# A change to a kernel

A Trainium2 kernel in raw Bass for eight cores. Each change is traced through the code before it is run; then its result is given, and at the end why.

## The inputs

From the reference program:

~~~python
kernel_name = 'mk_adj_resnorm_d1_adj_r2_348090'
_drawn_inputs = setup_inputs
def setup_inputs(seed: int=0):
    np.random.seed(seed)
    _w = jnp.asarray
    def _rec_inputs():
        import jax
        import jax.numpy as jnp
        _gk = jax.random.key(seed)
        x = -9.806e-05 + 1 * jax.random.normal(jax.random.fold_in(_gk, 1), (8192, 128), jnp.float32)
        _w = (1.0 + jnp.arange(8192, dtype=jnp.float32)) ** (-0.5)
        _w = _w / _w.mean()
        _pij = jnp.clip(0.00195312 * _w[:, None] * _w[None, :], 0.0, 1.0)
        _a = jax.random.uniform(jax.random.fold_in(_gk, 2), (8192, 8192)) < _pij
        _a = jnp.logical_or(_a, jnp.eye(8192, dtype=bool))
        _af = _a.astype(jnp.float32)
        adj = _af
        return (x, adj)
    x, adj = _rec_inputs()
    def _L0_gnn_setup():
        import jax, jax.numpy as jnp
        import numpy as np
        N, F_IN, HEADS, F_OUT = (2048, 128, 4, 32)
        DENSITY = 0.05
        key = jax.random.key(seed)
        k_x, k_adj, k_w, k_as, k_ad, k_b = jax.random.split(key, 6)
        x = jax.random.normal(k_x, (N, F_IN), dtype=jnp.float32)
        adj = (jax.random.uniform(k_adj, (N, N)) < DENSITY).astype(jnp.float32)
        adj = jnp.maximum(adj, jnp.eye(N, dtype=jnp.float32))
        weight = jax.random.normal(k_w, (HEADS * F_OUT, F_IN), dtype=jnp.float32) * 0.1
        att_src = jax.random.normal(k_as, (1, HEADS, F_OUT), dtype=jnp.float32) * 0.1
        att_dst = jax.random.normal(k_ad, (1, HEADS, F_OUT), dtype=jnp.float32) * 0.1
        bias = jax.random.normal(k_b, (HEADS * F_OUT,), dtype=jnp.float32) * 0.1
        return {'x': x, 'adj_matrix': adj, 'weight': weight, 'att_src': att_src, 'att_dst': att_dst, 'bias': bias}
    _L0_gnn_all = _L0_gnn_setup()
    _L0_gnn_in = {k: v for k, v in _L0_gnn_all.items() if k in ('weight', 'att_src', 'att_dst', 'bias')}
    del _L0_gnn_all
    return {'x': x, 'adj': adj, 'L0_gnn_weight': _L0_gnn_in['weight'], 'L0_gnn_att_src': _L0_gnn_in['att_src'], 'L0_gnn_att_dst': _L0_gnn_in['att_dst'], 'L0_gnn_bias': _L0_gnn_in['bias']}
def setup_inputs(seed=0):
    import zlib
    import numpy as np
    out = dict(_drawn_inputs(seed))
    spreads = {}
    factors = {}
    for name, (base, spread) in spreads.items():
        noise = np.random.default_rng([zlib.crc32(name.encode()), seed]).standard_normal(out[name].shape)
        drawn = base * np.exp(spread * noise) if base else spread * noise
        out[name] = jnp.asarray(drawn.astype(out[name].dtype))
    for name, factor in factors.items():
        out[name] = (out[name] * factor).astype(out[name].dtype)
    return out
~~~

## The kernel

This version passes the check below.

~~~python
from contextlib import ExitStack
import numpy as np
import concourse.bass as bass
from concourse import mybir
ALU = mybir.AluOpType
ACT = mybir.ActivationFunctionType
AX = mybir.AxisListType
F32 = mybir.dt.float32
I32 = mybir.dt.int32
F16 = mybir.dt.float16
BF16 = mybir.dt.bfloat16
F8 = mybir.dt.float8e4
P = 128
NCORES = 8
STEEP = 2.0 ** 30
FEATURE_SCALE = 2.0 ** 15
LEAK = 0.2
EPS = 1e-5
RING = 8
ROUND = 1
CHUNK = 8
PIECE = 8
VALS = 3
EARLY_STEPS = 4
HIGH_LAG = 1
LOW_LAG = 2
PART = 2
LAST_BY_TILE = 2
CUT = 2.0 ** -6
GROUPS = ((0, 1), (1, 2), (2, 4), (4, 8))
PE_ORDER = "p0 d0 d1 d2 d3 s0 s1 s2 s3 s4 p1 s5 s6 s7 p2 p3 t p4 b p5 p6 p7".split()
ACT_ORDER = "S p0 d0 d1 d2 d3 c0 p1 c1 p2 c2 p3 E e0 p4 p5 e1 h0 p6 h1 p7 q e2 h2 e3 S c3 h3".split()
DVE_ORDER = ("l0 l1 l2 t0 l3 f0 f1 l4 f2 f3 l5 l6 c0 l7 c1 c2 a f4 k0 k1 b t1 f5 g f6 t2 w0 r1 m0 m1 w1 r2 m2 x0 t3 r3 x1 x2 "
             "w2 c3 m3 w3 k2 k3 x3 f7").split()
ROW_HEADS = (3, 2, 1, 0)
EARLY_ROUNDS = 4
AHEAD = 2
BY_POOL = (2, 3)
ACT_HEADS = (2, 3, 2, 3, 3, 2, 3, 3)
FIRST_HEADS = (2, 2, 1, 2, 2, 2, 2, 1)
def gat_resnorm(nc, xT, x_own, adj, w_nat_in, w_t_in, att_src, att_dst, bias, out):
    K, N = xT.shape
    ND = x_own.shape[0]
    HEADS, FO = att_src.shape[1], att_src.shape[2]
    HF = HEADS * FO
    EXT = HF + 2 * HEADS
    NT, DT = N // P, ND // P
    NR, NCH, NPIECE = NT // ROUND, NT // CHUNK, 2 * NT // PIECE
    V = FO + 1
    HALF = 2 * V
    SPAN = 2 * HALF
    MERGED, LAST = HEADS - 1, HEADS - 1
    SHARED = MERGED * V
    FIRST_KIND = SHARED + HALF
    SECOND_KIND = FIRST_KIND + SHARED
    SUMS = SECOND_KIND + FIRST_KIND
    BANK = 512
    PER_BANK = BANK // EXT
    NH = ND // BANK
    NPART = DT // PART
    assert K == P and HF == P and ND == CHUNK * P and HEADS == 4 and SUMS <= BANK and DT == 8 and 2 * FIRST_KIND <= BANK
    assert NCH == 8 and HEADS * NT <= 256 and EXT <= 136
    assert RING == NCH and NT % RING == 0 and RING % ROUND == 0 and LAST_BY_TILE <= RING
    with ExitStack() as ctx:
        def sb(name, shape, dt=F32):
            return ctx.enter_context(nc.sbuf_tensor(name, shape, dt))
        def sem(name):
            return ctx.enter_context(nc.semaphore(name))
        ps = ctx.enter_context(nc.psum_tensor("ps", [P, DT, BANK], F32))
        feat = sb("feat", [P, NT, HEADS, SPAN], F16)
        x_cols = sb("x_cols", [P, NCH, ND])
        masks = sb("masks", [P, RING, HEADS, ND], F8)
        hs = sb("hs", [P, NT, EXT])
        d_rows = sb("d_rows", [P, HEADS, ND])
        val = sb("val", [P, VALS, PIECE * HF])
        s_all = sb("s_all", [P, NT, HEADS])
        wgt = sb("wgt", [P, 2, NT, HEADS])
        wgt_n = sb("wgt_n", [P, 2, NT, HEADS])
        w_s16 = sb("w_s16", [P, HEADS], BF16)
        w_abs = sb("w_abs", [P, HF + HEADS])
        x_max = sb("x_max", [P, NCH])
        size_w = sb("size_w", [P, HEADS])
        slack_w = sb("slack_w", [P, HEADS])
        ref_s = sb("ref_s", [P, HEADS])
        d_rel = sb("d_rel", [P, DT, HEADS])
        q_own = sb("q_own", [P, DT, HEADS + 1])
        part_max = sb("part_max", [P, HEADS + 1])
        row_max = sb("row_max", [HEADS + 1, 1])
        diag_max = sb("diag_max", [HEADS + 1, HEADS + 1])
        glob = sb("glob", [P, HEADS + 1])
        head_size = sb("head_size", [P, HEADS])
        inv_size = sb("inv_size", [P, HEADS])
        ident = sb("ident", [P, P])
        ones = sb("ones", [P, P])
        head_mask = sb("head_mask", [P, HEADS])
        w_nat = sb("w_nat", [P, K])
        att = sb("att", [P, 2])
        att_cols = sb("att_cols", [P, 8])
        w_ext = sb("w_ext", [P, EXT])
        w_rep = sb("w_rep", [P, HEADS, P])
        xb = sb("xb", [P, DT, HF])
        bias_rows = sb("bias_rows", [P, HF])
        inv_den = sb("inv_den", [P, DT, HEADS])
        stats = sb("stats", [P, DT, 6])
        mean_var = sb("mean_var", [P, DT, 2])
        var_eps = sb("var_eps", [P, DT])
        rstd = sb("rstd", [P, DT])
        minus_half = sb("minus_half", [P, DT])
        minus_mean = sb("minus_mean", [P, DT])
        shift = sb("shift", [P, DT])
        a_f8 = x_cols[:, :, :].bitcast(F8).rearrange("p c (j n) -> p (c j) n", n=ND)
        a_words = a_f8.bitcast(I32)
        m_words = masks[:, :, :, :].bitcast(I32)
        x16 = x_cols[:, :, :].bitcast(BF16).rearrange("p c (n k) -> p c n k", k=2)[:, :, :, 1]
        h_of = hs[:, :, 0:HF].rearrange("p t (h f) -> p t h f", h=HEADS)
        s_of = hs[:, :, HF:HF + HEADS]
        d_of = hs[:, 0:DT, HF + HEADS:EXT]
        wgt_s = w_rep[:, :, :].rearrange("p h (a b) -> p (h a b)", a=1).rearrange("p (k t h) -> p k t h", k=2, h=HEADS)
        hs_flat = hs[:, :, :].rearrange("p t k -> p (t k)")
        first_kind = ps[:, :, 0:FIRST_KIND].rearrange("p t (h v) -> p t h v", h=HEADS + 1)
        wanted = ps[:, :, FIRST_KIND:SECOND_KIND]
        second_kind = ps[:, :, SECOND_KIND:SUMS]
        both_kinds = ps[:, :, 0:2 * FIRST_KIND].rearrange("p t (q c) -> p t q c", q=2)
        y = hs_flat[:, 0:DT * HF].rearrange("p (t k) -> p t k", t=DT)
        main_rows = hs_flat[:, DT * HF:DT * (HF + FIRST_KIND)].rearrange("p (t k) -> p t k", t=DT)
        main = main_rows.rearrange("p t (h v) -> p t h v", h=HEADS + 1)
        by_level = feat[:, :, :, :].rearrange("p t h (l k v) -> p t l k h v", l=2, k=2)
        by_kind = feat[:, :, :, :].rearrange("p t h (l k v) -> p l k t h v", l=2, k=2)
        rough = ps[:, 7, 0:HEADS * NT]
        att_psum = ps[:, 7, 0:2 * HEADS]
        w_sums = ps[:, 6, 0:HF + HEADS]
        max_rows = ps[0:HEADS + 1, 6, 0:P]
        max_all = ps[:, 6, P:P + HEADS + 1]
        w_in = sem("w_in")
        att_in = sem("att_in")
        x_in = [sem(f"x_in{c}") for c in range(NCH)]
        own_in = sem("own_in")
        consts = sem("consts")
        w_psum = sem("w_psum")
        w_ready = sem("w_ready")
        att_ready = sem("att_ready")
        rel_ready = sem("rel_ready")
        d_rel_ready = sem("d_rel_ready")
        q_ready = sem("q_ready")
        proj_psum = sem("proj_psum")
        hs_copied = sem("hs_copied")
        d_psum = sem("d_psum")
        d_copied = sem("d_copied")
        x_maxed = sem("x_maxed")
        rough_psum = sem("rough_psum")
        s_ready = sem("s_ready")
        prep = sem("prep")
        max_psum = sem("max_psum")
        exps = sem("exps")
        wgt_ready = sem("wgt_ready")
        val_ready = sem("val_ready")
        high_done = sem("high_done")
        rest_done = sem("rest_done")
        den_done = sem("den_done")
        den_step = sem("den_step")
        den_by_pool = sem("den_by_pool")
        adj_in = [sem(f"adj_in{r}") for r in range(RING // ROUND)]
        cmp_s = sem("cmp_s")
        cmp_v = sem("cmp_v")
        left_out = sem("left_out")
        masks_ready = sem("masks_ready")
        tile_used = sem("tile_used")
        sums_done = sem("sums_done")
        epi = sem("epi")
        xb_ready = sem("xb_ready")
        mv_ready = sem("mv_ready")
        rstd_step = sem("rstd_step")
        shift_ready = sem("shift_ready")
        norm_by_scalar = sem("norm_by_scalar")
        norm_by_vector = sem("norm_by_vector")
        stored = sem("stored")
        def group_of(jt):
            return next(g for g, (first, end) in enumerate(GROUPS) if first * CHUNK <= jt < end * CHUNK)
        def act_heads(i):
            return FIRST_HEADS[i] if i < len(FIRST_HEADS) else ACT_HEADS[i % len(ACT_HEADS)]
        def by_scalar(i):
            return sum(act_heads(j) > 0 for j in range(i + 1))
        def rows_needed(h):
            return (ROW_HEADS.index(h) + 1) * NH
        def part(k):
            return slice(k * PART, (k + 1) * PART)
        def piece(n):
            return slice(n // 2 * PIECE, (n // 2 + 1) * PIECE), n % 2, val[:, n % VALS, :].rearrange(
                "p (t h f) -> p t h f", t=PIECE, h=HEADS)
        def columns(tiles, level, kind):
            first = level * HALF + kind * V
            return feat[:, tiles, :, first:first + FO]
        def pieces_at(i):
            n = i // 4 + 2
            return (n,) if i >= 8 and i % 4 == 0 and n < NPIECE else ()
        block = ctx.enter_context(nc.Block())
        @block.sync
        def _(sp):
            sp.dma_start(w_nat[:, :], w_nat_in).then_inc(w_in, 16)
            sp.dma_start(w_ext[:, 0:HF], w_t_in).then_inc(w_in, 16)
            for c in range(NCH):
                sp.dma_start(x_cols[:, c, :], xT[:, c * CHUNK * P:(c + 1) * CHUNK * P]).then_inc(x_in[c], 16)
            sp.wait_ge(tile_used, RING)
            sp.dma_start(xb[:, :, :], x_own.rearrange("(t p) k -> p t k", p=P)).then_inc(own_in, 16)
            sp.dma_start(bias_rows[:, :], bias.rearrange("(a n) -> a n", a=1).to_broadcast([P, HF])).then_inc(own_in, 16)
            for k in range(NPART):
                if k < NPART - 1:
                    sp.wait_ge(norm_by_scalar, k + 1)
                else:
                    sp.wait_ge(norm_by_vector, 1)
                sp.dma_start(out[k * PART * P:(k + 1) * PART * P, :].rearrange("(t p) k -> p t k", p=P),
                             y[:, part(k), :]).then_inc(stored, 16)
            sp.wait_ge(stored, 16 * NPART)
        @block.gpsimd
        def _(gp):
            gp.memset(ident[:, :], 0.0).then_inc(consts, 1)
            gp.memset(head_mask[:, :], 0.0).then_inc(consts, 1)
            gp.memset(ones[:, :], 1.0).then_inc(consts, 1)
            gp.memset(minus_half[:, :], -0.5).then_inc(consts, 1)
            gp.wait_ge(consts, 4)
            gp.affine_select(out=head_mask[:, :], in_=head_mask[:, :], compare_op=ALU.is_gt, fill=1.0,
                             base=0, pattern=[[FO, HEADS]], channel_multiplier=-1).then_inc(consts, 1)
            gp.affine_select(out=ident[:, :], in_=ident[:, :], compare_op=ALU.not_equal, fill=1.0,
                             base=0, pattern=[[-1, P]], channel_multiplier=1).then_inc(consts, 1)
            gp.wait_ge(consts, 6)
            gp.affine_select(out=head_mask[:, :], in_=head_mask[:, :], compare_op=ALU.is_gt, fill=0.0,
                             base=FO, pattern=[[FO, HEADS]], channel_multiplier=-1).then_inc(consts, 1)
            def load_edges(r):
                slot = r * ROUND % RING
                if r < RING // ROUND:
                    c = slot // (RING // 2)
                    gp.wait_ge(proj_psum, c + 1)
                    gp.wait_ge(x_maxed, c + 1)
                    gp.wait_ge(rough_psum, c + 1)
                    if r == 0:
                        gp.wait_ge(d_psum, HEADS * NH)
                    if r >= AHEAD:
                        gp.wait_ge(adj_in[r - AHEAD], 16)
                else:
                    gp.wait_ge(tile_used, (r + 1) * ROUND - RING)
                gp.dma_start(a_f8[:, slot:slot + ROUND, :],
                             adj[r * ROUND * P:(r + 1) * ROUND * P, :].rearrange("(j p) n -> p j n", p=P)
                             ).then_inc(adj_in[slot // ROUND], 16)
            for r in range(RING // ROUND):
                load_edges(r)
            for k, g in enumerate(BY_POOL):
                tiles = slice(GROUPS[g][0] * CHUNK, GROUPS[g][1] * CHUNK)
                last = by_kind[:, :, :, tiles, :, FO]
                gp.wait_ge(exps, g + 1)
                for kind in range(2):
                    op = gp.tensor_scalar(wgt_s[:, kind, tiles, :], wgt[:, kind, tiles, :], FEATURE_SCALE, 1.0, ALU.mult, ALU.mult)
                op.then_inc(den_step, 1)
                gp.wait_ge(den_step, 2 * k + 1)
                for kind in range(2):
                    op = gp.tensor_copy(last[:, 0, kind, :, :], wgt_s[:, kind, tiles, :])
                op.then_inc(den_step, 1)
                gp.wait_ge(den_step, 2 * k + 2)
                for kind in range(2):
                    op = gp.tensor_tensor(last[:, 1, kind, :, :], wgt_s[:, kind, tiles, :], last[:, 0, kind, :, :], ALU.subtract)
                op.then_inc(den_by_pool, 1)
            for r in range(RING // ROUND, NR):
                load_edges(r)
            gp.wait_ge(masks_ready, NR)
            gp.wait_ge(own_in, 32)
            gp.tensor_tensor(xb[:, :, :], xb[:, :, :],
                             bias_rows[:, :].rearrange("p (a n) -> p a n", a=1).to_broadcast([P, DT, HF]),
                             ALU.add).then_inc(xb_ready, 1)
            for k in range(NPART):
                gp.wait_ge(mv_ready, k + 1)
                gp.tensor_scalar(minus_mean[:, part(k)], mean_var[:, part(k), 0], -1.0, 1.0, ALU.mult, ALU.mult)
                gp.tensor_scalar(var_eps[:, part(k)], mean_var[:, part(k), 1], EPS, 1.0, ALU.add, ALU.mult).then_inc(rstd_step, 1)
                gp.wait_ge(rstd_step, 2 * k + 1)
                gp.tensor_tensor(rstd[:, part(k)], var_eps[:, part(k)], minus_half[:, part(k)], ALU.pow).then_inc(rstd_step, 1)
                if k < NPART - 1:
                    gp.wait_ge(rstd_step, 2 * k + 2)
                    gp.tensor_tensor(shift[:, part(k)], minus_mean[:, part(k)], rstd[:, part(k)], ALU.mult).then_inc(shift_ready, 1)
        @block.tensor
        def _(pe):
            pe.wait_ge(w_in, 32)
            pe.wait_ge(att_ready, 1)
            pe.matmul(att_psum, w_nat[:, :], att_cols[:, :], start=True, stop=True).then_inc(w_psum, 1)
            pe.wait_ge(w_ready, 3)
            pe.matmul(w_sums, ones[:, :], w_abs[:, :], start=True, stop=True).then_inc(w_psum, 1)
            def rough_terms(c):
                pe.wait_ge(x_in[c], 16)
                if c == 0:
                    pe.wait_ge(w_ready, 4)
                for t in range(CHUNK):
                    place = (c * CHUNK + t) * HEADS
                    mm = pe.matmul(rough[:, place:place + HEADS], x16[:, c, t * P:(t + 1) * P], w_s16[:, :],
                                   start=True, stop=True)
                mm.then_inc(rough_psum, 1)
            def project(c):
                pe.wait_ge(x_in[c], 16)
                if c == 1:
                    pe.wait_ge(d_copied, HEADS * NH)
                if c >= 2:
                    pe.wait_ge(hs_copied, c - 1)
                for t in range(CHUNK):
                    bank, place = 3 * (c % 2) + t // PER_BANK, t % PER_BANK * EXT
                    mm = pe.matmul(ps[:, bank, place:place + EXT], x_cols[:, c, t * P:(t + 1) * P], w_ext[:, :],
                                   start=True, stop=True)
                mm.then_inc(proj_psum, 1)
            def destination_rows(k):
                if k == 0:
                    pe.wait_ge(w_ready, 4)
                for half in range(NH):
                    n = k * NH + half
                    if n >= 3:
                        pe.wait_ge(d_copied, n - 2)
                    pe.matmul(ps[:, 3 + n % 3, :], w_rep[:, ROW_HEADS[k], :], x_cols[:, 0, half * BANK:(half + 1) * BANK],
                              start=True, stop=True).then_inc(d_psum, 1)
            def turn_largest(_):
                pe.wait_ge(prep, 2)
                pe.transpose(max_rows, part_max[:, :], ident[:, :]).then_inc(max_psum, 1)
            def spread_largest(_):
                pe.wait_ge(prep, 4)
                pe.matmul(max_all, ones[0:HEADS + 1, :], diag_max[:, :], start=True, stop=True).then_inc(max_psum, 1)
            for what in PE_ORDER:
                {"s": rough_terms, "p": project, "d": destination_rows, "t": turn_largest, "b": spread_largest}[what[0]](
                    int(what[1:] or 0))
            def products(jt, t):
                slot, nodes = jt % RING, slice(t * P, (t + 1) * P)
                for h in range(MERGED):
                    for level in range(2):
                        pe.matmul(both_kinds[:, t, :, h * V:(h + 1) * V], masks[:, slot, h, nodes],
                                  feat[:, jt, h, level * HALF:(level + 1) * HALF].rearrange("p (k v) -> p k v", k=2),
                                  start=jt == 0 and h == 0 and level == 0, stop=False, skip_group_check=True)
                for kind in range(2):
                    place = kind * SECOND_KIND + SHARED
                    pe.matmul(ps[:, t, place:place + HALF], masks[:, slot, LAST, nodes] if kind == 0 else a_f8[:, RING + slot, nodes], by_level[:, jt, :, kind, LAST, :],
                              start=False, stop=False, skip_group_check=True)
                for level in range(2):
                    mm = pe.matmul(ps[:, t, SECOND_KIND:SECOND_KIND + SHARED], a_f8[:, slot, nodes],
                                   by_level[:, jt, level, 1, 0:MERGED, :],
                                   start=False, stop=jt == NT - 1 and level == 1, skip_group_check=True)
                if jt == NT - 1:
                    mm.then_inc(sums_done, 1)
                elif t == DT - 1:
                    mm.then_inc(tile_used, 1)
            def tile_ready(jt):
                if jt % ROUND == 0:
                    pe.wait_ge(masks_ready, jt // ROUND + 1)
                if jt % PIECE == 0:
                    pe.wait_ge(rest_done, 2 * (jt // PIECE) + 2)
                    for g, (first, _) in enumerate(GROUPS):
                        if jt == first * CHUNK:
                            if g in BY_POOL:
                                pe.wait_ge(den_by_pool, BY_POOL.index(g) + 1)
                            else:
                                pe.wait_ge(den_done, 2 * (g + 1))
            pe.wait_ge(hs_copied, NCH)
            pe.wait_ge(prep, 5)
            for jt in range(NT - LAST_BY_TILE):
                tile_ready(jt)
                for t in range(DT):
                    products(jt, t)
            for t in range(DT):
                for jt in range(NT - LAST_BY_TILE, NT):
                    if t == 0:
                        tile_ready(jt)
                    products(jt, t)
        @block.scalar
        def _(act):
            with nc.allow_non_contiguous_dma(reason="two columns of 128 values"):
                act.dma_start(att[:, 0:1], att_src.rearrange("a h (f o) -> (a h f) o", o=1)).then_inc(att_in, 16)
                act.dma_start(att[:, 1:2], att_dst.rearrange("a h (f o) -> (a h f) o", o=1)).then_inc(att_in, 16)
            def compare(i):
                if i >= RING:
                    act.wait_ge(tile_used, i - RING + 1)
                act.wait_ge(s_ready, group_of(i) + 1)
                if i == 0:
                    act.wait_ge(d_copied, HEADS * NH)
                for h in range(act_heads(i)):
                    op = act.activation(masks[:, i % RING, h, :], d_rows[:, h, :], ACT.Sigmoid,
                                        bias=s_all[:, i, h:h + 1], saturate=False)
                op.then_inc(cmp_s, 1)
            def high(n):
                tiles, kind, v = piece(n)
                act.wait_ge(val_ready, n + 1)
                act.activation(columns(tiles, 0, kind), v, ACT.Copy).then_inc(high_done, 1)
            def copy_projected(c):
                act.wait_ge(proj_psum, c + 1)
                for b, first in enumerate(range(0, CHUNK, PER_BANK)):
                    n = min(PER_BANK, CHUNK - first)
                    op = act.activation(hs[:, c * CHUNK + first:c * CHUNK + first + n, :],
                                        ps[:, 3 * (c % 2) + b, 0:n * EXT].rearrange("p (t k) -> p t k", t=n), ACT.Copy)
                op.then_inc(hs_copied, 1)
            def copy_row(k):
                for half in range(NH):
                    n = k * NH + half
                    act.wait_ge(d_psum, n + 1)
                    act.activation(d_rows[:, ROW_HEADS[k], half * BANK:(half + 1) * BANK], ps[:, 3 + n % 3, :],
                                   ACT.Copy).then_inc(d_copied, 1)
            def exponentials(g):
                tiles = slice(GROUPS[g][0] * CHUNK, GROUPS[g][1] * CHUNK)
                act.wait_ge(rel_ready, g + 1)
                act.activation(wgt[:, 0, tiles, :], s_of[:, tiles, :], ACT.Exp, scale=1.0 / STEEP)
                act.activation(wgt[:, 1, tiles, :], s_of[:, tiles, :], ACT.Exp, scale=LEAK / STEEP).then_inc(exps, 1)
            def own_exponentials(_):
                act.wait_ge(d_rel_ready, 1)
                act.activation(q_own[:, :, 0:HEADS], d_rel[:, :, :], ACT.Exp, scale=(1.0 - LEAK) / STEEP)
                act.activation(q_own[:, :, HEADS], d_rel[:, :, LAST], ACT.Exp, scale=(1.0 - LEAK) / STEEP).then_inc(q_ready, 1)
            def load_table(func):
                return lambda _: act.preload_act_table(func)
            for what in ACT_ORDER:
                {"S": load_table(ACT.Sigmoid), "E": load_table(ACT.Exp), "p": copy_projected, "d": copy_row,
                 "e": exponentials, "q": own_exponentials, "h": high, "c": compare}[what[0]](int(what[1:] or 0))
            for i in range(EARLY_STEPS, NT):
                compare(i)
                for n in pieces_at(i - HIGH_LAG):
                    high(n)
            for k in range(NPART - 1):
                act.wait_ge(shift_ready, k + 1)
                for t in range(part(k).start, part(k).stop):
                    op = act.activation(y[:, t, :], y[:, t, :], ACT.Identity, bias=shift[:, t:t + 1], scale=rstd[:, t:t + 1])
                op.then_inc(norm_by_scalar, 1)
        @block.vector
        def _(dve):
            dve.wait_ge(att_in, 32)
            dve.wait_ge(consts, 7)
            dve.tensor_scalar(att_cols[:, 0:HEADS], head_mask[:, :], att[:, 0:1], STEEP, ALU.mult, ALU.mult)
            dve.tensor_scalar(att_cols[:, HEADS:8], head_mask[:, :], att[:, 1:2], STEEP, ALU.mult, ALU.mult).then_inc(att_ready, 1)
            dve.wait_ge(w_psum, 1)
            dve.wait_ge(w_in, 32)
            dve.tensor_copy(w_ext[:, HF:EXT], att_psum).then_inc(w_ready, 1)
            dve.tensor_copy(w_s16[:, :], att_psum[:, 0:HEADS]).then_inc(w_ready, 1)
            dve.wait_ge(w_ready, 1)
            dve.tensor_reduce(w_abs[:, :], w_ext[:, 0:HF + HEADS].rearrange("p (k o) -> p k o", o=1), AX.X, ALU.max,
                              apply_absolute_value=True).then_inc(w_ready, 1)
            dve.tensor_copy(w_rep[:, :, :], att_psum[:, HEADS:8].rearrange("p (h o) -> p h o", o=1)
                            .to_broadcast([P, HEADS, P])).then_inc(w_ready, 1)
            dve.wait_ge(w_psum, 2)
            dve.tensor_reduce(size_w[:, :], w_sums[:, 0:HF].rearrange("p (h f) -> p h f", h=HEADS), AX.X, ALU.max)
            dve.tensor_scalar(slack_w[:, :], w_sums[:, HF:HF + HEADS], CUT, None, ALU.mult).then_inc(w_ready, 1)
            rows_there = set()
            def comparison(i, h):
                if h not in rows_there:
                    dve.wait_ge(d_copied, rows_needed(h))
                    rows_there.add(h)
                return dve.tensor_scalar(masks[:, i % RING, h, :], d_rows[:, h, :],
                                         s_all[:, i, h:h + 1], 0.0, ALU.add, ALU.is_gt, saturate=False)
            early = set()
            def compare_last_head(i):
                dve.wait_ge(s_ready, group_of(i) + 1)
                comparison(i, HEADS - 1)
                early.add(i)
            def compare(i):
                if i >= RING:
                    dve.wait_ge(tile_used, i - RING + 1)
                dve.wait_ge(s_ready, group_of(i) + 1)
                for h in range(act_heads(i), HEADS - (i in early)):
                    op = comparison(i, h)
                op.then_inc(cmp_v, 1)
            def keep_edges(r):
                first = r * ROUND
                slots = slice(first % RING, first % RING + ROUND)
                dve.wait_ge(cmp_v, first + ROUND)
                dve.wait_ge(cmp_s, by_scalar(first + ROUND - 1))
                dve.wait_ge(adj_in[first % RING // ROUND], 16 * (first // RING + 1))
                if r == 0:
                    dve.wait_ge(proj_psum, 4)
                    dve.wait_ge(rough_psum, 4)
                dve.scalar_tensor_tensor(out=a_words[:, slice(RING + slots.start, RING + slots.stop), :], in0=m_words[:, slots, LAST, :], scalar=-1,
                                         in1=a_words[:, slots, :], op0=ALU.bitwise_xor, op1=ALU.bitwise_and).then_inc(left_out, 1)
                edges = a_words[:, slots, :].rearrange("p j (a w) -> p j a w", a=1).to_broadcast([P, ROUND, MERGED, ND // 4])
                dve.tensor_tensor(m_words[:, slots, 0:MERGED, :], m_words[:, slots, 0:MERGED, :], edges, ALU.bitwise_and)
                dve.wait_ge(left_out, r + 1)
                dve.tensor_tensor(m_words[:, slots, LAST, :], m_words[:, slots, LAST, :], a_words[:, slots, :],
                                  ALU.bitwise_and).then_inc(masks_ready, 1)
            def multiply(n):
                tiles, kind, v = piece(n)
                dve.tensor_tensor(v, h_of[:, tiles, :, :],
                                  wgt_n[:, kind, tiles, :].rearrange("p t (h o) -> p t h o", o=1)
                                  .to_broadcast([P, PIECE, HEADS, FO]), ALU.mult).then_inc(val_ready, 1)
            def low(n):
                tiles, kind, v = piece(n)
                dve.wait_ge(high_done, n + 1)
                dve.tensor_tensor(columns(tiles, 1, kind), v, columns(tiles, 0, kind), ALU.subtract).then_inc(rest_done, 1)
            def terms(g):
                tiles = slice(GROUPS[g][0] * CHUNK, GROUPS[g][1] * CHUNK)
                dve.wait_ge(hs_copied, GROUPS[g][1])
                dve.tensor_copy(s_all[:, tiles, :], s_of[:, tiles, :]).then_inc(s_ready, 1)
            def relative(g):
                n = (GROUPS[g][1] - GROUPS[g][0]) * CHUNK
                tiles = slice(GROUPS[g][0] * CHUNK, GROUPS[g][1] * CHUNK)
                dve.wait_ge(s_ready, g + 1)
                dve.tensor_tensor(s_of[:, tiles, :], s_all[:, tiles, :],
                                  ref_s[:, :].rearrange("p (a h) -> p a h", a=1).to_broadcast([P, n, HEADS]),
                                  ALU.subtract).then_inc(rel_ready, 1)
            def weights(g):
                n = (GROUPS[g][1] - GROUPS[g][0]) * CHUNK
                tiles = slice(GROUPS[g][0] * CHUNK, GROUPS[g][1] * CHUNK)
                last = by_kind[:, :, :, tiles, :, FO]
                dve.wait_ge(exps, g + 1)
                for kind in range(2):
                    op = dve.scalar_tensor_tensor(out=wgt_n[:, kind, tiles, :], in0=wgt[:, kind, tiles, :],
                                                  scalar=FEATURE_SCALE,
                                                  in1=inv_size[:, :].rearrange("p (a h) -> p a h", a=1)
                                                  .to_broadcast([P, n, HEADS]), op0=ALU.mult, op1=ALU.mult)
                op.then_inc(wgt_ready, 1)
                if g in BY_POOL:
                    dve.wait_ge(wgt_ready, g + 1)
                    return
                for kind in range(2):
                    op = dve.tensor_scalar(last[:, 0, kind, :, :], wgt[:, kind, tiles, :], FEATURE_SCALE, None, ALU.mult)
                op.then_inc(den_done, 1)
                dve.wait_ge(den_done, 2 * g + 1)
                for kind in range(2):
                    op = dve.scalar_tensor_tensor(out=last[:, 1, kind, :, :], in0=wgt[:, kind, tiles, :],
                                                  scalar=FEATURE_SCALE, in1=last[:, 0, kind, :, :],
                                                  op0=ALU.mult, op1=ALU.subtract)
                op.then_inc(den_done, 1)
                dve.wait_ge(wgt_ready, g + 1)
            def largest(c):
                dve.wait_ge(x_in[c], 16)
                dve.tensor_reduce(x_max[:, c:c + 1], x_cols[:, c, :], AX.X, ALU.max,
                                  apply_absolute_value=True).then_inc(x_maxed, 1)
            def maxima(_):
                dve.wait_ge(rough_psum, NCH)
                dve.tensor_reduce(part_max[:, 0:HEADS], rough.rearrange("p (t h) -> p h t", h=HEADS), AX.X,
                                  ALU.max).then_inc(prep, 1)
                dve.wait_ge(x_maxed, NCH)
                dve.tensor_reduce(part_max[:, HEADS:HEADS + 1], x_max[:, :], AX.X, ALU.max).then_inc(prep, 1)
            def maxima_of_all(_):
                dve.wait_ge(max_psum, 1)
                dve.tensor_reduce(row_max[:, :], max_rows, AX.X, ALU.max).then_inc(prep, 1)
                dve.wait_ge(prep, 3)
                dve.tensor_scalar(diag_max[:, :], ident[0:HEADS + 1, 0:HEADS + 1], row_max[:, 0:1], None,
                                  ALU.mult).then_inc(prep, 1)
            def references(_):
                dve.wait_ge(max_psum, 2)
                dve.tensor_copy(glob[:, :], max_all).then_inc(prep, 1)
                dve.wait_ge(prep, 5)
                dve.wait_ge(w_ready, 5)
                dve.scalar_tensor_tensor(out=ref_s[:, :], in0=slack_w[:, :], scalar=glob[:, HEADS:HEADS + 1],
                                         in1=glob[:, 0:HEADS], op0=ALU.mult, op1=ALU.add).then_inc(prep, 1)
                dve.tensor_scalar(head_size[:, :], size_w[:, :], glob[:, HEADS:HEADS + 1], 1e-30, ALU.mult,
                                  ALU.max).then_inc(prep, 1)
                dve.wait_ge(prep, 7)
                relative(0)
                dve.reciprocal(inv_size[:, :], head_size[:, :]).then_inc(prep, 1)
                dve.tensor_tensor(d_rel[:, :, :], d_of, ref_s[:, :].rearrange("p (a h) -> p a h", a=1)
                                  .to_broadcast([P, DT, HEADS]), ALU.add).then_inc(d_rel_ready, 1)
                dve.wait_ge(prep, 8)
            for what in DVE_ORDER:
                {"t": terms, "r": relative, "w": weights, "m": multiply, "x": low, "c": compare, "k": keep_edges,
                 "l": largest, "f": compare_last_head, "a": maxima, "b": maxima_of_all, "g": references}[what[0]](int(what[1:] or 0))
            EPI = 8
            def attention(k):
                tiles = part(k)
                dve.wait_ge(sums_done, tiles.stop)
                if k == 0:
                    dve.wait_ge(q_ready, 1)
                dve.tensor_tensor(main[:, tiles, :, :], first_kind[:, tiles, :, :],
                                  q_own[:, tiles, :].rearrange("p t (h o) -> p t h o", o=1)
                                  .to_broadcast([P, PART, HEADS + 1, V]), ALU.mult).then_inc(epi, 1)
                dve.wait_ge(epi, k * EPI + 1)
                dve.tensor_tensor(main_rows[:, tiles, :], main_rows[:, tiles, :], second_kind[:, tiles, :],
                                  ALU.add).then_inc(epi, 1)
                dve.wait_ge(epi, k * EPI + 2)
                dve.tensor_tensor(main[:, tiles, LAST, :], main[:, tiles, LAST, :], main[:, tiles, HEADS, :], ALU.add)
                dve.tensor_tensor(main_rows[:, tiles, 0:SHARED], main_rows[:, tiles, 0:SHARED], wanted[:, tiles, :],
                                  ALU.subtract).then_inc(epi, 1)
                dve.wait_ge(epi, k * EPI + 3)
                dve.reciprocal(inv_den[:, tiles, :], main[:, tiles, 0:HEADS, FO]).then_inc(epi, 1)
                dve.wait_ge(epi, k * EPI + 4)
                dve.tensor_tensor(inv_den[:, tiles, :], inv_den[:, tiles, :],
                                  head_size[:, :].rearrange("p (a h) -> p a h", a=1).to_broadcast([P, PART, HEADS]),
                                  ALU.mult).then_inc(epi, 1)
                dve.wait_ge(epi, k * EPI + 5)
                dve.tensor_tensor(y[:, tiles, :].rearrange("p t (h f) -> p t h f", h=HEADS),
                                  main[:, tiles, 0:HEADS, 0:FO],
                                  inv_den[:, tiles, :].rearrange("p t (h o) -> p t h o", o=1)
                                  .to_broadcast([P, PART, HEADS, FO]), ALU.mult).then_inc(epi, 1)
            def residual_stats(k):
                tiles = part(k)
                if k == 0:
                    dve.wait_ge(xb_ready, 1)
                dve.wait_ge(epi, k * EPI + 6)
                dve.tensor_tensor(y[:, tiles, :], y[:, tiles, :], xb[:, tiles, :], ALU.add).then_inc(epi, 1)
                dve.wait_ge(epi, k * EPI + 7)
                for t in range(tiles.start, tiles.stop):
                    op = dve.bn_stats(stats[:, t, :], y[:, t, :])
                op.then_inc(epi, 1)
                dve.wait_ge(epi, k * EPI + 8)
                for t in range(tiles.start, tiles.stop):
                    op = dve.bn_aggr(mean_var[:, t, :], stats[:, t, :])
                op.then_inc(mv_ready, 1)
            def normalise_last():
                dve.wait_ge(rstd_step, 2 * NPART)
                for t in range(part(NPART - 1).start, part(NPART - 1).stop):
                    op = dve.tensor_scalar(y[:, t, :], y[:, t, :], mean_var[:, t, 0:1], rstd[:, t:t + 1],
                                           ALU.subtract, ALU.mult)
                op.then_inc(norm_by_vector, 1)
            for i in range(EARLY_STEPS, NT):
                compare(i)
                if i % ROUND == 0 and i // ROUND > EARLY_ROUNDS:
                    keep_edges(i // ROUND - 1)
                for n in pieces_at(i - LOW_LAG):
                    low(n)
                for n in pieces_at(i):
                    multiply(n)
            keep_edges(NR - 1)
            for k in range(NPART):
                attention(k)
                residual_stats(k)
            normalise_last()
def kernel(x, adj, L0_gnn_weight, L0_gnn_att_src, L0_gnn_att_dst, L0_gnn_bias):
    import concourse.bacc as bacc
    from concourse.bass_utils import run_bass_kernel_spmd
    x, adj, weight = np.asarray(x), np.asarray(adj), np.asarray(L0_gnn_weight)
    rows = x.shape[0] // NCORES
    shared = {"in_w_nat": weight, "in_w_t": np.ascontiguousarray(weight.T), "in_att_src": np.asarray(L0_gnn_att_src),
              "in_att_dst": np.asarray(L0_gnn_att_dst), "in_bias": np.asarray(L0_gnn_bias)}
    in_maps = []
    for core in range(NCORES):
        own = slice(core * rows, (core + 1) * rows)
        x_c = np.roll(x, -core * rows, axis=0)
        in_maps.append({"in_xT": np.ascontiguousarray(x_c.T), "in_x_own": np.ascontiguousarray(x[own]),
                        "in_adj": np.roll(np.ascontiguousarray(adj[:, own]), -core * rows, axis=0), **shared})
    nc = bacc.Bacc("TRN2", target_bir_lowering=False, num_devices=NCORES)
    names = ["xT", "x_own", "adj", "w_nat", "w_t", "att_src", "att_dst", "bias"]
    args = [nc.dram_tensor("in_" + n, in_maps[0]["in_" + n].shape, mybir.dt.from_np(in_maps[0]["in_" + n].dtype), kind="ExternalInput").ap()
            for n in names]
    out = nc.dram_tensor("out_rows", (rows, x.shape[1]), F32, kind="ExternalOutput").ap()
    gat_resnorm(nc, *args, out)
    r = run_bass_kernel_spmd(nc, in_maps, core_ids=list(range(NCORES)))
    return np.concatenate([r.results[core]["out_rows"] for core in range(NCORES)], axis=0)
~~~

## The check

Each version is built for the chip and then run in the instruction-level simulator with its race detector on. The run must end, and the outputs must be finite and agree with the reference within bounds. A version can fail by a data race, a semaphore race, a deadlock, NaN or inf, wrong values, a read of memory that it has not written, or a refusal by the build. The simulator fills memory that was never written with NaN and refuses most reads of bytes that still belong to an earlier tile. The race detector takes semaphore waits and drains, with what follows from them, as order. Queue order serves between TensorE's matmuls and transposes, except in the row-tile case below; on another engine it does not order a compute instruction's write after an earlier compute instruction's read, whatever the distance. It also counts as data races, when nothing orders them, two engines on one PSUM bank and 32-partition quadrant, reads included; two matmuls from different row tiles of one tiling mode into one bank and quadrant; and two Pool instructions in which different Q7 cores both read or both write the same 16 partitions, the cores being counted from each operand's start partition. A wait on an engine's compute instruction covers its earlier compute instructions. Most reads of SBUF or PSUM bytes last written under another tensor's name are refused, padding included.

## Change 1, to the kernel above

~~~diff
--- before.py
+++ after.py
@@ -22,8 +22,7 @@
 PIECE = 8
 VALS = 3
 EARLY_STEPS = 4
-HIGH_LAG = 1
-LOW_LAG = 2
+LOW_LAG = 5
 PART = 2
 LAST_BY_TILE = 2
 CUT = 2.0 ** -6
@@ -35,7 +34,8 @@
 ROW_HEADS = (3, 2, 1, 0)
 EARLY_ROUNDS = 4
 AHEAD = 2
-BY_POOL = (2, 3)
+BY_DMA = 4
+TURN = -0x7FFF8000
 ACT_HEADS = (2, 3, 2, 3, 3, 2, 3, 3)
 FIRST_HEADS = (2, 2, 1, 2, 2, 2, 2, 1)
 def gat_resnorm(nc, xT, x_own, adj, w_nat_in, w_t_in, att_src, att_dst, bias, out):
@@ -48,7 +48,7 @@
     NR, NCH, NPIECE = NT // ROUND, NT // CHUNK, 2 * NT // PIECE
     V = FO + 1
     HALF = 2 * V
-    SPAN = 2 * HALF
+    ROW = HEADS * V
     MERGED, LAST = HEADS - 1, HEADS - 1
     SHARED = MERGED * V
     FIRST_KIND = SHARED + HALF
@@ -67,12 +67,12 @@
         def sem(name):
             return ctx.enter_context(nc.semaphore(name))
         ps = ctx.enter_context(nc.psum_tensor("ps", [P, DT, BANK], F32))
-        feat = sb("feat", [P, NT, HEADS, SPAN], F16)
+        feat = sb("feat", [P, 2, 2, NT, ROW], F16)
         x_cols = sb("x_cols", [P, NCH, ND])
         masks = sb("masks", [P, RING, HEADS, ND], F8)
         hs = sb("hs", [P, NT, EXT])
         d_rows = sb("d_rows", [P, HEADS, ND])
-        val = sb("val", [P, VALS, PIECE * HF])
+        val = sb("val", [P, VALS, PIECE * ROW])
         s_all = sb("s_all", [P, NT, HEADS])
         wgt = sb("wgt", [P, 2, NT, HEADS])
         wgt_n = sb("wgt_n", [P, 2, NT, HEADS])
@@ -115,7 +115,6 @@
         h_of = hs[:, :, 0:HF].rearrange("p t (h f) -> p t h f", h=HEADS)
         s_of = hs[:, :, HF:HF + HEADS]
         d_of = hs[:, 0:DT, HF + HEADS:EXT]
-        wgt_s = w_rep[:, :, :].rearrange("p h (a b) -> p (h a b)", a=1).rearrange("p (k t h) -> p k t h", k=2, h=HEADS)
         hs_flat = hs[:, :, :].rearrange("p t k -> p (t k)")
         first_kind = ps[:, :, 0:FIRST_KIND].rearrange("p t (h v) -> p t h v", h=HEADS + 1)
         wanted = ps[:, :, FIRST_KIND:SECOND_KIND]
@@ -124,8 +123,7 @@
         y = hs_flat[:, 0:DT * HF].rearrange("p (t k) -> p t k", t=DT)
         main_rows = hs_flat[:, DT * HF:DT * (HF + FIRST_KIND)].rearrange("p (t k) -> p t k", t=DT)
         main = main_rows.rearrange("p t (h v) -> p t h v", h=HEADS + 1)
-        by_level = feat[:, :, :, :].rearrange("p t h (l k v) -> p t l k h v", l=2, k=2)
-        by_kind = feat[:, :, :, :].rearrange("p t h (l k v) -> p l k t h v", l=2, k=2)
+        by_head = feat[:, :, :, :, :].rearrange("p l k t (h v) -> p l k t h v", h=HEADS)
         rough = ps[:, 7, 0:HEADS * NT]
         att_psum = ps[:, 7, 0:2 * HEADS]
         w_sums = ps[:, 6, 0:HF + HEADS]
@@ -156,9 +154,10 @@
         val_ready = sem("val_ready")
         high_done = sem("high_done")
         rest_done = sem("rest_done")
-        den_done = sem("den_done")
-        den_step = sem("den_step")
-        den_by_pool = sem("den_by_pool")
+        den_ready = sem("den_ready")
+        high_in = [sem(f"high_in{k}") for k in range(VALS)]
+        turned = sem("turned")
+        low_in = [sem(f"low_in{k}") for k in range(VALS)]
         adj_in = [sem(f"adj_in{r}") for r in range(RING // ROUND)]
         cmp_s = sem("cmp_s")
         cmp_v = sem("cmp_v")
@@ -186,13 +185,19 @@
             return slice(k * PART, (k + 1) * PART)
         def piece(n):
             return slice(n // 2 * PIECE, (n // 2 + 1) * PIECE), n % 2, val[:, n % VALS, :].rearrange(
-                "p (t h f) -> p t h f", t=PIECE, h=HEADS)
-        def columns(tiles, level, kind):
-            first = level * HALF + kind * V
-            return feat[:, tiles, :, first:first + FO]
+                "p (t h v) -> p t h v", t=PIECE, h=HEADS)
+        def rows(n, level):
+            return feat[:, level, n % 2, n // 2 * PIECE:(n // 2 + 1) * PIECE, :].rearrange("p t k -> p (t k)")
+        def rest_landed(engine, n):
+            if n < BY_DMA:
+                engine.wait_ge(rest_done, n + 1)
+            else:
+                engine.wait_ge(low_in[n % VALS], 16 * ((n - BY_DMA) // VALS + 1))
+        def high_landed(engine, n):
+            engine.wait_ge(high_in[n % VALS], 16 * ((n - BY_DMA) // VALS + 1))
         def pieces_at(i):
-            n = i // 4 + 2
-            return (n,) if i >= 8 and i % 4 == 0 and n < NPIECE else ()
+            n = i // 4 + 3
+            return (n,) if i >= 4 and i % 4 == 0 and n < NPIECE else ()
         block = ctx.enter_context(nc.Block())
         @block.sync
         def _(sp):
@@ -241,25 +246,34 @@
                 gp.dma_start(a_f8[:, slot:slot + ROUND, :],
                              adj[r * ROUND * P:(r + 1) * ROUND * P, :].rearrange("(j p) n -> p j n", p=P)
                              ).then_inc(adj_in[slot // ROUND], 16)
-            for r in range(RING // ROUND):
+            def denominators(n):
+                tiles, kind, v = piece(n)
+                gp.wait_ge(exps, group_of(tiles.start) + 1)
+                if n >= VALS:
+                    rest_landed(gp, n - VALS)
+                gp.tensor_scalar(v[:, :, :, FO], wgt[:, kind, tiles, :], FEATURE_SCALE, 1.0, ALU.mult, ALU.mult).then_inc(den_ready, 1)
+            def high_by_dma(n):
+                gp.wait_ge(val_ready, n + 1)
+                gp.wait_ge(den_ready, n + 1)
+                gp.dma_start(rows(n, 0), val[:, n % VALS, :]).then_inc(high_in[n % VALS], 16)
+            def low_by_dma(n):
+                gp.wait_ge(turned, n - BY_DMA + 1)
+                gp.dma_start(rows(n, 1), val[:, n % VALS, :], accum_op=ALU.add).then_inc(low_in[n % VALS], 16)
+            for r in range(4):
                 load_edges(r)
-            for k, g in enumerate(BY_POOL):
-                tiles = slice(GROUPS[g][0] * CHUNK, GROUPS[g][1] * CHUNK)
-                last = by_kind[:, :, :, tiles, :, FO]
-                gp.wait_ge(exps, g + 1)
-                for kind in range(2):
-                    op = gp.tensor_scalar(wgt_s[:, kind, tiles, :], wgt[:, kind, tiles, :], FEATURE_SCALE, 1.0, ALU.mult, ALU.mult)
-                op.then_inc(den_step, 1)
-                gp.wait_ge(den_step, 2 * k + 1)
-                for kind in range(2):
-                    op = gp.tensor_copy(last[:, 0, kind, :, :], wgt_s[:, kind, tiles, :])
-                op.then_inc(den_step, 1)
-                gp.wait_ge(den_step, 2 * k + 2)
-                for kind in range(2):
-                    op = gp.tensor_tensor(last[:, 1, kind, :, :], wgt_s[:, kind, tiles, :], last[:, 0, kind, :, :], ALU.subtract)
-                op.then_inc(den_by_pool, 1)
-            for r in range(RING // ROUND, NR):
+            denominators(0)
+            denominators(1)
+            for r in range(4, 6):
                 load_edges(r)
+            denominators(2)
+            denominators(3)
+            for r in range(6, NR):
+                load_edges(r)
+                for n in pieces_at(r - LOW_LAG - 4):
+                    low_by_dma(n)
+                for n in pieces_at(r - 3):
+                    denominators(n)
+                    high_by_dma(n)
             gp.wait_ge(masks_ready, NR)
             gp.wait_ge(own_in, 32)
             gp.tensor_tensor(xb[:, :, :], xb[:, :, :],
@@ -324,15 +338,15 @@
                 for h in range(MERGED):
                     for level in range(2):
                         pe.matmul(both_kinds[:, t, :, h * V:(h + 1) * V], masks[:, slot, h, nodes],
-                                  feat[:, jt, h, level * HALF:(level + 1) * HALF].rearrange("p (k v) -> p k v", k=2),
+                                  by_head[:, level, :, jt, h, :],
                                   start=jt == 0 and h == 0 and level == 0, stop=False, skip_group_check=True)
                 for kind in range(2):
                     place = kind * SECOND_KIND + SHARED
-                    pe.matmul(ps[:, t, place:place + HALF], masks[:, slot, LAST, nodes] if kind == 0 else a_f8[:, RING + slot, nodes], by_level[:, jt, :, kind, LAST, :],
+                    pe.matmul(ps[:, t, place:place + HALF], masks[:, slot, LAST, nodes] if kind == 0 else a_f8[:, RING + slot, nodes], by_head[:, :, kind, jt, LAST, :],
                               start=False, stop=False, skip_group_check=True)
                 for level in range(2):
                     mm = pe.matmul(ps[:, t, SECOND_KIND:SECOND_KIND + SHARED], a_f8[:, slot, nodes],
-                                   by_level[:, jt, level, 1, 0:MERGED, :],
+                                   feat[:, level, 1, jt, 0:SHARED],
                                    start=False, stop=jt == NT - 1 and level == 1, skip_group_check=True)
                 if jt == NT - 1:
                     mm.then_inc(sums_done, 1)
@@ -342,13 +356,8 @@
                 if jt % ROUND == 0:
                     pe.wait_ge(masks_ready, jt // ROUND + 1)
                 if jt % PIECE == 0:
-                    pe.wait_ge(rest_done, 2 * (jt // PIECE) + 2)
-                    for g, (first, _) in enumerate(GROUPS):
-                        if jt == first * CHUNK:
-                            if g in BY_POOL:
-                                pe.wait_ge(den_by_pool, BY_POOL.index(g) + 1)
-                            else:
-                                pe.wait_ge(den_done, 2 * (g + 1))
+                    rest_landed(pe, 2 * (jt // PIECE))
+                    rest_landed(pe, 2 * (jt // PIECE) + 1)
             pe.wait_ge(hs_copied, NCH)
             pe.wait_ge(prep, 5)
             for jt in range(NT - LAST_BY_TILE):
@@ -376,9 +385,9 @@
                                         bias=s_all[:, i, h:h + 1], saturate=False)
                 op.then_inc(cmp_s, 1)
             def high(n):
-                tiles, kind, v = piece(n)
                 act.wait_ge(val_ready, n + 1)
-                act.activation(columns(tiles, 0, kind), v, ACT.Copy).then_inc(high_done, 1)
+                act.wait_ge(den_ready, n + 1)
+                act.activation(rows(n, 0), val[:, n % VALS, :], ACT.Copy).then_inc(high_done, 1)
             def copy_projected(c):
                 act.wait_ge(proj_psum, c + 1)
                 for b, first in enumerate(range(0, CHUNK, PER_BANK)):
@@ -408,8 +417,6 @@
                  "e": exponentials, "q": own_exponentials, "h": high, "c": compare}[what[0]](int(what[1:] or 0))
             for i in range(EARLY_STEPS, NT):
                 compare(i)
-                for n in pieces_at(i - HIGH_LAG):
-                    high(n)
             for k in range(NPART - 1):
                 act.wait_ge(shift_ready, k + 1)
                 for t in range(part(k).start, part(k).stop):
@@ -470,13 +477,17 @@
                                   ALU.bitwise_and).then_inc(masks_ready, 1)
             def multiply(n):
                 tiles, kind, v = piece(n)
-                dve.tensor_tensor(v, h_of[:, tiles, :, :],
+                if n >= BY_DMA + VALS:
+                    rest_landed(dve, n - VALS)
+                dve.tensor_tensor(v[:, :, :, 0:FO], h_of[:, tiles, :, :],
                                   wgt_n[:, kind, tiles, :].rearrange("p t (h o) -> p t h o", o=1)
                                   .to_broadcast([P, PIECE, HEADS, FO]), ALU.mult).then_inc(val_ready, 1)
             def low(n):
-                tiles, kind, v = piece(n)
                 dve.wait_ge(high_done, n + 1)
-                dve.tensor_tensor(columns(tiles, 1, kind), v, columns(tiles, 0, kind), ALU.subtract).then_inc(rest_done, 1)
+                dve.tensor_tensor(rows(n, 1), val[:, n % VALS, :], rows(n, 0), ALU.subtract).then_inc(rest_done, 1)
+            def turn(n):
+                high_landed(dve, n)
+                dve.tensor_scalar(rows(n, 1).bitcast(I32), rows(n, 0).bitcast(I32), TURN, None, ALU.bitwise_xor).then_inc(turned, 1)
             def terms(g):
                 tiles = slice(GROUPS[g][0] * CHUNK, GROUPS[g][1] * CHUNK)
                 dve.wait_ge(hs_copied, GROUPS[g][1])
@@ -491,7 +502,6 @@
             def weights(g):
                 n = (GROUPS[g][1] - GROUPS[g][0]) * CHUNK
                 tiles = slice(GROUPS[g][0] * CHUNK, GROUPS[g][1] * CHUNK)
-                last = by_kind[:, :, :, tiles, :, FO]
                 dve.wait_ge(exps, g + 1)
                 for kind in range(2):
                     op = dve.scalar_tensor_tensor(out=wgt_n[:, kind, tiles, :], in0=wgt[:, kind, tiles, :],
@@ -499,18 +509,6 @@
                                                   in1=inv_size[:, :].rearrange("p (a h) -> p a h", a=1)
                                                   .to_broadcast([P, n, HEADS]), op0=ALU.mult, op1=ALU.mult)
                 op.then_inc(wgt_ready, 1)
-                if g in BY_POOL:
-                    dve.wait_ge(wgt_ready, g + 1)
-                    return
-                for kind in range(2):
-                    op = dve.tensor_scalar(last[:, 0, kind, :, :], wgt[:, kind, tiles, :], FEATURE_SCALE, None, ALU.mult)
-                op.then_inc(den_done, 1)
-                dve.wait_ge(den_done, 2 * g + 1)
-                for kind in range(2):
-                    op = dve.scalar_tensor_tensor(out=last[:, 1, kind, :, :], in0=wgt[:, kind, tiles, :],
-                                                  scalar=FEATURE_SCALE, in1=last[:, 0, kind, :, :],
-                                                  op0=ALU.mult, op1=ALU.subtract)
-                op.then_inc(den_done, 1)
                 dve.wait_ge(wgt_ready, g + 1)
             def largest(c):
                 dve.wait_ge(x_in[c], 16)
@@ -598,7 +596,7 @@
                 if i % ROUND == 0 and i // ROUND > EARLY_ROUNDS:
                     keep_edges(i // ROUND - 1)
                 for n in pieces_at(i - LOW_LAG):
-                    low(n)
+                    turn(n)
                 for n in pieces_at(i):
                     multiply(n)
             keep_edges(NR - 1)
~~~

### Trace

1. The diff, hunk by hunk.
- Constants: `HIGH_LAG` and `BY_POOL` go; `LOW_LAG = 5`, `BY_DMA = 4` and `TURN` come.
- `feat` becomes `[P, 2, 2, NT, ROW]` (level, kind, tile, head×V); `val` grows to `PIECE * ROW` per slot.
- Views: `wgt_s`, `by_level` and `by_kind` go; `by_head` comes.
- Semaphores: `den_done`, `den_step` and `den_by_pool` go; `den_ready`, `high_in[3]`, `turned` and `low_in[3]` come.
- Helpers: `columns` goes; `rows`, `rest_landed` and `high_landed` come; `pieces_at` moves to n = i//4 + 3 from i = 4.
- Pool: denominators per piece, a casting DMA for high, an accumulating DMA for low, interleaved with the edge loads.
- PE: new feature slices and waits.
- ACT: `high` only for pieces 0..3.
- DVE: guarded `multiply`, `turn`, and no denominator work in `weights`.

2. Space. NT=64, V=33, ROW=132. `feat` is 2·2·64·132·2 = 67584 bytes, as before. `val` is 3·1056·4 = 12672 against 12288.
- Large tensors: feat 67584, x_cols 32768, masks 32768, hs 34816, d_rows 16384 and val 12672 make 196992.
- s_all, wgt and wgt_n add 5120: 202112. w_s16 and w_abs add 536: 202648. x_max through inv_size add 464: 203112.
- ident, ones, head_mask, w_nat, att and att_cols add 1592: 204704. w_ext, w_rep, xb and bias_rows add 7200: 211904. inv_den through shift add 544: 212448.
- Usable space is about 208 KiB, some 212,800 bytes. Rounding each tensor to 32 bytes adds about 224, giving 212672. It fits, by little more than 100 bytes.

3. Names. `SPAN`, `columns`, `wgt_s`, `by_level`, `by_kind` and `last` have no remaining uses in the changed code, and the den_* waits in `tile_ready` and `weights` went with their increments.

4. PE operands. `by_head[:, level, :, jt, h, :]` is [P,2,33] with kind step 8448 elements; its output `both_kinds[..]` is [P,2,33]. `by_head[:, :, kind, jt, LAST, :]` is [2,33] with step 16896, for a 66-column output. Both steps are below 32768. `feat[:, level, 1, jt, 0:SHARED]` is 99 contiguous elements, heads 0..2 with V=33. The sums land in the same columns as before.

5. Are all bytes of `val` written before the whole-slot reads? `multiply` writes columns 0:32 of each head, `denominators` writes column 32, and 8·4·33 = 1056. `high` waits for `val_ready` and `den_ready` at n+1, and `high_by_dma` waits for both too. The two writers touch disjoint bytes.

6. Startup on four engines. Pool loads edges 0..3, then `denominators(0)` waits exps 1. `e0` waits rel_ready 1 from `g`; `k0 k1` before it need only loads 0 and 1. ACT `e1 h0 p6 h1 p7` needs m0, m1 and den_ready 1, 2; DVE issues m0, m1 and m2 before x0. `denominators(2)` needs exps 2, from r1. `denominators(3)` needs rest_done 1, from x0, which needs h0. `t3` needs p7, which follows h1. `h2` needs m2 and den_ready 3, neither behind t3. `k2 k3` use loads already issued. No cycle appears.

7. Slot reuse for pieces 3..6, where `multiply` has no guard (it starts at n ≥ 7). Is m3 ordered after x0 read slot 0? DVE queue order does not suffice. Between them `w2` increments `wgt_ready` after x2 and ends with `dve.wait_ge(wgt_ready, g + 1)`, which covers x0, x1 and x2. That also serves m4 (slot 1, i=4) and m5 (slot 2, i=8). For m6 (slot 0, i=12) the earlier reader is x3; `dve.wait_ge(left_out, r + 1)` in `keep_edges(4)` at i=5 lies between. ACT's reads precede through `high_done` in each x. Pool's own rewrite waits `rest_landed(gp, n - VALS)`.

8. Pieces from 4 on. With n = k+3: multiply at DVE i=4k, high DMA at Pool r=4k+3, turn at i=4k+5, low DMA at r=4k+9.
- First, k=1: i=4, r=7, i=9, r=13.
- Last, k=12 (n=15): i=48, r=51, i=53, r=57. All are inside loops ending at 63.

9. Could the crossing waits lock? Pool r=7 waits val_ready 5, from DVE i=4, which needs nothing from later loads. Pool r=13 needs tile_used 6 and `turned` 1; DVE i=9 needs tile_used 2 and load 8. DVE multiply at i=4k (k ≥ 4) waits low(n-3), issued at r=4k-3, before load 4k-1 that DVE has already consumed in `keep_edges(4k-1)`. PE at jt=8j needs piece 2j+1, issued at r=8j+1 after tile_used ≥ 8j-6, already met. Its turn at i=8j-3 needs tile_used 8j-10. At jt=56, r=57 needs tile_used 50. Every wait looks backwards.

10. Semaphore sharing. `low_in[1]` serves pieces 4, 7, 10 and 13 with targets 16, 32, 48 and 64. Can piece 7's DMA help meet 16? Its `turned` follows high 7, after multiply 7, which waits `low_in[1]` ≥ 16. One DMA per semaphore is in flight. `high_in` is separated likewise, because high 7 needs val_ready 8. This is the one-per-slot arrangement the Trainium skill's DMA page asks for.

11. Data order around the DMAs. `turn` waits high_in before reading high and writing negated high; `low_by_dma` waits `turned`, so the accumulating DMA starts with its destination written. PE, Pool and DVE wait for the full low count, which transitively covers the high DMA's reads of `val` and writes of `feat`. No other access of those destination bytes runs beside the accumulate.

12. Arithmetic of `turn`. TURN = -0x7FFF8000 is pattern 0x80008000, flipping both fp16 signs in a word. As fp32 it is exact too (65535·2^15), so either immediate path reaches the same integer. The bitcast rows are 1056 fp16 = 528 words, offset in multiples of 264 bytes. An int32 bitwise operation on DVE is legal, and the Trainium skill states XOR exact in raw-bit mode.

13. DMA legality. Both are issued from GpSimd, and the Trainium skill ties casting and accumulation to that queue. Does fp32 into fp16 with add round before adding? If so low would be zero, and one fp16 level would remain. The skill does not say where the combined cast rounds, nor that the combination is refused. With the sum formed wide, low = val - high, the old residual.

14. Weighing. Capacity, startup, ring reuse, semaphore counts and shapes close. The riskiest access is the accumulating, casting DMA into `rows(n, 1)`; its ordering closes with `gp.wait_ge(turned, n - BY_DMA + 1)`. Its rounding (F) or acceptance by the builder (H) is the residual doubt. The expectation is a pass.

Verdict before the run: it passes the check (chance of passing: 73 in 100).

### Result

The version passed the check.

## Why change 1 passed

A near version deadlocked:

~~~text
DeadlockException: Deadlock detected!
simulate(): machine quiescent with 41 timeline(s) still parked — deadlock:
  core 0 I-1281: parked on SemWait { wait: SyncWait { sync_type: semaphore, id: 151, ant_name: Some("masks_ready"), wait_mode: sem_ge_imm, wait_value: Some(10), wait_reg: None }, receive_overhead_ns: 29 }
  core 0 I-1298: parked on Dev
~~~

From that version to this one:

~~~diff
--- before.py
+++ after.py
@@ -268,7 +268,5 @@
             denominators(2)
             denominators(3)
-            for r in range(6, RING):
-                load_edges(r)
-            for r in range(RING, NR):
+            for r in range(6, NR):
                 load_edges(r)
                 for n in pieces_at(r - LOW_LAG - 4):
~~~

The easiest place to break is the start of Pool's steady loop. `pieces_at(r - 3)` first yields a piece at r = 7, where i = 4 gives n = 4. `for r in range(6, NR):` includes that trip, so `denominators(4)` and `high_by_dma(4)` run, `den_ready` reaches 5 and `high_in[1]` reaches 16.

The near version loaded r = 6 and 7 in a bare loop and began the piece work at `RING` = 8. Piece 4 then got neither instruction.

DVE at i = 9 runs `keep_edges(8)`, which brings `masks_ready` to 9, then `turn(4)` waits for `high_in[1]` at 16. PE at jt = 9 waits for 10, as the message's `masks_ready` wait shows. The printed part of the message does not name the DVE wait; it follows from the code, since only `keep_edges(9)` at i = 10, behind `turn(4)` in DVE's queue, can bring `masks_ready` to 10.

Pool, by the code, also stops at r = 11: `denominators(5)` is only its fifth, while `high_by_dma(5)` waits for `den_ready` 6. So piece 7's DMA, the next on `high_in[1]`, is never issued.

The rule comes from the code: a wait whose value counts every piece needs every earlier piece's increment on its semaphore, so with these counts the first trip of each schedule must be issued.

The trace in hindsight. The forecast was right. Step 8 decided it, with "First, k=1: i=4, r=7, i=9, r=13": the r = 7 trip is exactly what the near version dropped. Step 9 then showed that the waits look backwards, and step 5 named the `den_ready` condition. Step 13 rested on a guess about rounding in a DMA that casts and accumulates; the run settles that the builder accepts it and that the simulated values stay within bounds. The chip's rounding there is not run.

To carry over. When per-piece work is moved into another engine's loop, compute the first iteration at which the shifted schedule yields a piece and check that the loop range includes it, because one skipped piece leaves every later wait on the same count short.
